# Row maxima of the causal scores in the attention phase: a fused vector add-and-max against a widened mask tile

A Trainium2 kernel in raw Bass, reviewed for correctness before it was run.

## The reference

~~~python
import numpy as np
import jax
import jax.numpy as jnp
def _softmax(x, axis=-1):
    return jax.nn.softmax(x, axis=axis)
def _gelu(x):
    return jax.nn.gelu(x, approximate=True)
def _silu(x):
    return jax.nn.silu(x)
def _sigmoid(x):
    return jax.nn.sigmoid(x)
def _layernorm(x, axis=-1, eps=1e-05):
    m = jnp.mean(x, axis=axis, keepdims=True)
    v = jnp.var(x, axis=axis, keepdims=True)
    return (x - m) / jnp.sqrt(v + eps)
def _scatter_add(tgt, idx, src, axis=0):
    return tgt.at[idx].add(src)
def _segment_sum(src, seg, n):
    return jax.ops.segment_sum(src, seg, n)
kernel_name = 'mk_decoder_preln_d1_seqx_r4_5d173c'
def setup_inputs(seed: int=0):
    np.random.seed(seed)
    _w = jnp.asarray
    def _rec_inputs():
        import jax
        import jax.numpy as jnp
        _rk = jax.random.key(seed)
        x = 7.22e-05 + 1 * jax.random.normal(jax.random.fold_in(_rk, 1), (8, 512, 256), jnp.float32)
        _lenS = 512 - jax.random.randint(jax.random.fold_in(_rk, 7), (8,), 0, max(1, 512 // 4) + 1, jnp.int32)
        _lenS2 = 64 - jax.random.randint(jax.random.fold_in(_rk, 8), (8,), 0, max(1, 64 // 4) + 1, jnp.int32)
        _ctx_1024P = jax.random.normal(jax.random.fold_in(_rk, 11), (8, 16, 256), jnp.float32)
        _ctx_1024c = jax.random.dirichlet(jax.random.fold_in(_rk, 511), 0.3 * jnp.ones((16,), jnp.float32), (8, 64))
        _ctx_1024t = jnp.einsum('bsk,bkd->bsd', _ctx_1024c, _ctx_1024P)
        _ctx_1024t = _ctx_1024t * jax.lax.rsqrt(jnp.mean(jnp.square(_ctx_1024t)) + 1e-12) * 0.953939
        ctx_1024 = 4.13588e-05 + 0.999923 * (_ctx_1024t + 0.3 * jax.random.normal(jax.random.fold_in(_rk, 611), (8, 64, 256), jnp.float32))
        return (x, ctx_1024)
    x, ctx_1024 = _rec_inputs()
    def _L0_attn_setup():
        import jax, jax.numpy as jnp
        import numpy as np
        B, S, E = (4, 512, 256)
        H, KVH = (16, 4)
        D = E // H
        QL, KVL = (64, 32)
        ROPE_BASE = 10000.0
        def _rope(x):
            d = x.shape[-1]
            inv_freq = 1.0 / ROPE_BASE ** (jnp.arange(0, d, 2, dtype=jnp.float32) / d)
            t = jnp.arange(x.shape[1], dtype=jnp.float32)
            freqs = jnp.outer(t, inv_freq)
            cos = jnp.cos(freqs)[None, :, None, :].astype(x.dtype)
            sin = jnp.sin(freqs)[None, :, None, :].astype(x.dtype)
            x1, x2 = (x[..., ::2], x[..., 1::2])
            r1 = x1 * cos - x2 * sin
            r2 = x1 * sin + x2 * cos
            return jnp.stack([r1, r2], axis=-1).reshape(x.shape)
        key = jax.random.key(seed)
        ks = jax.random.split(key, 7)
        s = 0.02
        return {'x': jax.random.normal(ks[0], (B, S, E), dtype=jnp.float32), 'Wqa': jax.random.normal(ks[1], (E, QL), dtype=jnp.float32) * s, 'Wqb': jax.random.normal(ks[2], (QL, E), dtype=jnp.float32) * s, 'Wkva': jax.random.normal(ks[3], (E, KVL), dtype=jnp.float32) * s, 'Wkvb': jax.random.normal(ks[4], (KVL, KVH * D * 2), dtype=jnp.float32) * s, 'Wout': jax.random.normal(ks[5], (E, E), dtype=jnp.float32) * s, 'bout': jax.random.normal(ks[6], (E,), dtype=jnp.float32) * s}
    _L0_attn_all = _L0_attn_setup()
    _L0_attn_in = {k: v for k, v in _L0_attn_all.items() if k in ('Wqa', 'Wqb', 'Wkva', 'Wkvb', 'Wout', 'bout')}
    del _L0_attn_all
    def _L0_xattn_setup():
        import jax, jax.numpy as jnp
        import numpy as np
        DIM = 256
        HEADS = 16
        DIM_HEAD = 64
        INNER = HEADS * DIM_HEAD
        MLP = 1024
        EPS = 1e-05
        def _layernorm(x, g, b):
            mu = jnp.mean(x, axis=-1, keepdims=True)
            var = jnp.mean(jnp.square(x - mu), axis=-1, keepdims=True)
            return (x - mu) * jax.lax.rsqrt(var + EPS) * g + b
        def _l2norm(x):
            n = jnp.sqrt(jnp.sum(jnp.square(x), axis=-1, keepdims=True))
            return x / jnp.maximum(n, 1e-12)
        def _split_heads(x, B, N):
            return x.reshape(B, N, HEADS, DIM_HEAD).transpose(0, 2, 1, 3)
        key = jax.random.key(seed)
        ks = jax.random.split(key, 16)
        B, N = (4, 512)
        s = 0.02
        return {'Q': jax.random.normal(ks[0], (B, N, DIM), jnp.float32), 'K': jax.random.normal(ks[1], (B, N, DIM), jnp.float32), 'V': jax.random.normal(ks[2], (B, N, DIM), jnp.float32), 'wq': jax.random.normal(ks[3], (DIM, INNER), jnp.float32) * s, 'wk': jax.random.normal(ks[4], (DIM, INNER), jnp.float32) * s, 'wv': jax.random.normal(ks[5], (DIM, INNER), jnp.float32) * s, 'wo': jax.random.normal(ks[6], (INNER, DIM), jnp.float32) * s, 'bo': jnp.zeros((DIM,), jnp.float32), 'w1': jax.random.normal(ks[7], (DIM, MLP), jnp.float32) * s, 'b1': jnp.zeros((MLP,), jnp.float32), 'w2': jax.random.normal(ks[8], (MLP, DIM), jnp.float32) * s, 'b2': jnp.zeros((DIM,), jnp.float32), 'ln1_g': jnp.ones((DIM,), jnp.float32), 'ln1_b': jnp.zeros((DIM,), jnp.float32), 'ln2_g': jnp.ones((DIM,), jnp.float32), 'ln2_b': jnp.zeros((DIM,), jnp.float32)}
    _L0_xattn_all = _L0_xattn_setup()
    _L0_xattn_in = {k: v for k, v in _L0_xattn_all.items() if k in ('wq', 'wk', 'wv', 'wo', 'bo', 'w1', 'b1', 'w2', 'b2', 'ln1_g', 'ln1_b', 'ln2_g', 'ln2_b')}
    del _L0_xattn_all
    def _L0_ffn_setup():
        import jax, jax.numpy as jnp
        import numpy as np
        EMB = 256
        FF = 4 * EMB
        def _ternary(w):
            scale = jnp.maximum(jnp.mean(jnp.abs(w)), 1e-08)
            w_t = jnp.clip(jnp.round(w / scale), -1.0, 1.0)
            return w + jax.lax.stop_gradient(w_t - w)
        key = jax.random.key(seed)
        kx, k1, k2, kb1, kb2 = jax.random.split(key, 5)
        x = jax.random.normal(kx, (4, 512, EMB), dtype=jnp.float32)
        lim1 = 1.0 / np.sqrt(EMB)
        lim2 = 1.0 / np.sqrt(FF)
        W1 = jax.random.uniform(k1, (FF, EMB), jnp.float32, -lim1, lim1)
        b1 = jax.random.uniform(kb1, (FF,), jnp.float32, -lim1, lim1)
        W2 = jax.random.uniform(k2, (EMB, FF), jnp.float32, -lim2, lim2)
        b2 = jax.random.uniform(kb2, (EMB,), jnp.float32, -lim2, lim2)
        return {'x': x, 'W1': W1, 'b1': b1, 'W2': W2, 'b2': b2}
    _L0_ffn_all = _L0_ffn_setup()
    _L0_ffn_in = {k: v for k, v in _L0_ffn_all.items() if k in ('W1', 'b1', 'W2', 'b2')}
    del _L0_ffn_all
    return {'x': x, 'ctx_1024': ctx_1024, 'L0_attn_Wqa': _L0_attn_in['Wqa'], 'L0_attn_Wqb': _L0_attn_in['Wqb'], 'L0_attn_Wkva': _L0_attn_in['Wkva'], 'L0_attn_Wkvb': _L0_attn_in['Wkvb'], 'L0_attn_Wout': _L0_attn_in['Wout'], 'L0_attn_bout': _L0_attn_in['bout'], 'L0_xattn_wq': _L0_xattn_in['wq'], 'L0_xattn_wk': _L0_xattn_in['wk'], 'L0_xattn_wv': _L0_xattn_in['wv'], 'L0_xattn_wo': _L0_xattn_in['wo'], 'L0_xattn_bo': _L0_xattn_in['bo'], 'L0_xattn_w1': _L0_xattn_in['w1'], 'L0_xattn_b1': _L0_xattn_in['b1'], 'L0_xattn_w2': _L0_xattn_in['w2'], 'L0_xattn_b2': _L0_xattn_in['b2'], 'L0_xattn_ln1_g': _L0_xattn_in['ln1_g'], 'L0_xattn_ln1_b': _L0_xattn_in['ln1_b'], 'L0_xattn_ln2_g': _L0_xattn_in['ln2_g'], 'L0_xattn_ln2_b': _L0_xattn_in['ln2_b'], 'L0_ffn_W1': _L0_ffn_in['W1'], 'L0_ffn_b1': _L0_ffn_in['b1'], 'L0_ffn_W2': _L0_ffn_in['W2'], 'L0_ffn_b2': _L0_ffn_in['b2']}
def reference(x, ctx_1024, L0_attn_Wqa, L0_attn_Wqb, L0_attn_Wkva, L0_attn_Wkvb, L0_attn_Wout, L0_attn_bout, L0_xattn_wq, L0_xattn_wk, L0_xattn_wv, L0_xattn_wo, L0_xattn_bo, L0_xattn_w1, L0_xattn_b1, L0_xattn_w2, L0_xattn_b2, L0_xattn_ln1_g, L0_xattn_ln1_b, L0_xattn_ln2_g, L0_xattn_ln2_b, L0_ffn_W1, L0_ffn_b1, L0_ffn_W2, L0_ffn_b2):
    import jax
    import jax.numpy as jnp
    def _L0_attn_ref(x, Wqa, Wqb, Wkva, Wkvb, Wout, bout):
        import jax, jax.numpy as jnp
        import numpy as np
        B, S, E = (4, 512, 256)
        H, KVH = (16, 4)
        D = E // H
        QL, KVL = (64, 32)
        ROPE_BASE = 10000.0
        def _rope(x):
            d = x.shape[-1]
            inv_freq = 1.0 / ROPE_BASE ** (jnp.arange(0, d, 2, dtype=jnp.float32) / d)
            t = jnp.arange(x.shape[1], dtype=jnp.float32)
            freqs = jnp.outer(t, inv_freq)
            cos = jnp.cos(freqs)[None, :, None, :].astype(x.dtype)
            sin = jnp.sin(freqs)[None, :, None, :].astype(x.dtype)
            x1, x2 = (x[..., ::2], x[..., 1::2])
            r1 = x1 * cos - x2 * sin
            r2 = x1 * sin + x2 * cos
            return jnp.stack([r1, r2], axis=-1).reshape(x.shape)
        b, s, _ = x.shape
        scale = D ** (-0.5)
        q = (x @ Wqa @ Wqb).reshape(b, s, H, D)
        kv = (x @ Wkva @ Wkvb).reshape(b, s, KVH, D, 2)
        k, v = (kv[..., 0], kv[..., 1])
        q = _rope(q)
        k = _rope(k)
        g = H // KVH
        k = jnp.repeat(k, g, axis=2)
        v = jnp.repeat(v, g, axis=2)
        scores = jnp.einsum('bqhd,bkhd->bhqk', q, k) * scale
        causal = jnp.triu(jnp.ones((s, s), dtype=bool), k=1)
        scores = jnp.where(causal[None, None], -jnp.inf, scores)
        w = jax.nn.softmax(scores, axis=-1)
        out = jnp.einsum('bhqk,bkhd->bqhd', w, v).reshape(b, s, E)
        return out @ Wout + bout
    def _L0_xattn_ref(Q, K, V, wq, wk, wv, wo, bo, w1, b1, w2, b2, ln1_g, ln1_b, ln2_g, ln2_b):
        import jax, jax.numpy as jnp
        import numpy as np
        DIM = 256
        HEADS = 16
        DIM_HEAD = 64
        INNER = HEADS * DIM_HEAD
        MLP = 1024
        EPS = 1e-05
        def _layernorm(x, g, b):
            mu = jnp.mean(x, axis=-1, keepdims=True)
            var = jnp.mean(jnp.square(x - mu), axis=-1, keepdims=True)
            return (x - mu) * jax.lax.rsqrt(var + EPS) * g + b
        def _l2norm(x):
            n = jnp.sqrt(jnp.sum(jnp.square(x), axis=-1, keepdims=True))
            return x / jnp.maximum(n, 1e-12)
        def _split_heads(x, B, N):
            return x.reshape(B, N, HEADS, DIM_HEAD).transpose(0, 2, 1, 3)
        B, Nq, _ = Q.shape
        Nk = K.shape[1]
        Qn = _layernorm(Q, ln1_g, ln1_b)
        Kn = _layernorm(K, ln1_g, ln1_b)
        Vn = _layernorm(V, ln1_g, ln1_b)
        q = _split_heads(Qn @ wq, B, Nq)
        k = _split_heads(Kn @ wk, B, Nk)
        v = _split_heads(Vn @ wv, B, Nk)
        qn = _l2norm(q)
        kn = _l2norm(k)
        attn = jnp.einsum('bhqd,bhkd->bhqk', qn, kn)
        out = jnp.einsum('bhqk,bhkd->bhqd', attn, v)
        out = out.transpose(0, 2, 1, 3).reshape(B, Nq, INNER)
        x = Q + out @ wo + bo
        xn = _layernorm(x, ln2_g, ln2_b)
        h = jax.nn.gelu(xn @ w1 + b1, approximate=False)
        return x + h @ w2 + b2
    def _L0_ffn_ref(x, W1, b1, W2, b2):
        import jax, jax.numpy as jnp
        import numpy as np
        EMB = 256
        FF = 4 * EMB
        def _ternary(w):
            scale = jnp.maximum(jnp.mean(jnp.abs(w)), 1e-08)
            w_t = jnp.clip(jnp.round(w / scale), -1.0, 1.0)
            return w + jax.lax.stop_gradient(w_t - w)
        h = jnp.einsum('bsd,fd->bsf', x, _ternary(W1)) + b1
        h = jax.nn.gelu(h, approximate=False)
        out = jnp.einsum('bsf,df->bsd', h, _ternary(W2)) + b2
        return out
    x = x + _L0_attn_ref(_layernorm(x, axis=-1), L0_attn_Wqa, L0_attn_Wqb, L0_attn_Wkva, L0_attn_Wkvb, L0_attn_Wout, L0_attn_bout)
    x = x + _L0_xattn_ref(_layernorm(x, axis=-1), ctx_1024, ctx_1024, L0_xattn_wq, L0_xattn_wk, L0_xattn_wv, L0_xattn_wo, L0_xattn_bo, L0_xattn_w1, L0_xattn_b1, L0_xattn_w2, L0_xattn_b2, L0_xattn_ln1_g, L0_xattn_ln1_b, L0_xattn_ln2_g, L0_xattn_ln2_b)
    x = x + _L0_ffn_ref(_layernorm(x, axis=-1), L0_ffn_W1, L0_ffn_b1, L0_ffn_W2, L0_ffn_b2)
    return x
_drawn_inputs = setup_inputs
def setup_inputs(seed=0):
    import zlib
    import numpy as np
    out = dict(_drawn_inputs(seed))
    spreads = {'L0_xattn_bo': (0.0, 0.533),
     'L0_xattn_b1': (0.0, 0.557),
     'L0_xattn_b2': (0.0, 0.551),
     'L0_xattn_ln1_g': (1.0, 0.2),
     'L0_xattn_ln1_b': (0.0, 0.367),
     'L0_xattn_ln2_g': (1.0, 0.6),
     'L0_xattn_ln2_b': (0.0, 2.0)}
    factors = {'L0_attn_Wqa': 8.0,
     'L0_attn_Wqb': 8.0,
     'L0_attn_Wkva': 8.0,
     'L0_attn_Wkvb': 8.0,
     'L0_attn_Wout': 8.0,
     'L0_attn_bout': 15.154,
     'L0_ffn_b1': 22.701,
     'L0_ffn_b2': 64.0}
    for name, (base, spread) in spreads.items():
        noise = np.random.default_rng([zlib.crc32(name.encode()), seed]).standard_normal(out[name].shape)
        drawn = base * np.exp(spread * noise) if base else spread * noise
        out[name] = jnp.asarray(drawn.astype(out[name].dtype))
    for name, factor in factors.items():
        out[name] = (out[name] * factor).astype(out[name].dtype)
    return out
~~~

## The kernel before

This version passed the check below.

Parts that the change does not touch are left out, as marked.

~~~python
from contextlib import ExitStack
import numpy as np
import concourse.bass as bass
from concourse import mybir
F32 = mybir.dt.float32
F32R = mybir.dt.float32r
BF16 = mybir.dt.bfloat16
ALU = mybir.AluOpType
ACT = mybir.ActivationFunctionType
AX_X = mybir.AxisListType.X
P = 128
B = 8
S = 512
TT = S // P
E = 256
C = E // P
H = 16
KVH = 4
G = H // KVH
D = E // H
QL = 64
KVL = 32
R = QL + KVL
XH = 16
XD = 64
XI = XH * XD
XT = XI // P
CTX = 64
FT = 1024 // P
EPS = 1e-5
ROPE_BASE = 10000.0
SCALE = float(D) ** -0.5
MASKED = -3.0e38
PAIRS = [(0, 0), (0, 1), (0, 2), (1, 0), (1, 1), (2, 0)]
PARTS = 3
SROWS = len(PAIRS) * D
MROWS = 3
SPLIT = 512
def rope_tables():
# ... lines 40 to 45 left out
    return np.stack([np.tile(cos, (n, 1)), np.tile(sin, (n, 1))]).astype(np.float32)
def causal_mask():
    q = np.arange(P)
    return np.where(q[None, :] <= q[:, None], 0.0, MASKED).astype(np.float32)
def head_selectors():
    spread = np.zeros((XT, P, P), np.float32)
# ... lines 52 to 66 left out
def project_phase(nc, a, scr):
    with ExitStack() as ctx:
        def sb(name, shape, dt):
            return ctx.enter_context(nc.sbuf_tensor("p1_" + name, shape, dt))
        def ps(name, shape):
            return ctx.enter_context(nc.psum_tensor("p1_" + name, shape, F32))
        def sem(name):
            return ctx.enter_context(nc.semaphore("p1_" + name))
        UNITS = 3
        RING = 2 * UNITS
        T0_AT = 3
        NOUT = 3 * 16
        KW = KVH * D
        ident = sb("ident", [P, P], F32)
        wa = sb("wa", [P, C, R], F32)
        wq = sb("wq", [R, E], F32)
# ... lines 83 to 143 left out
        def _(sp):
            sp.wait_ge(zeroed, 2)
            sp.sem_inc(zeroed, -2)
            for dst, src in ((wa[:, :, 0:QL], a["L0_attn_Wqa"].rearrange("(c p) r -> p c r", p=P)),
                             (wa[:, :, QL:R], a["L0_attn_Wkva"].rearrange("(c p) r -> p c r", p=P)),
                             (wq[0:QL, :], a["L0_attn_Wqb"]),
                             (wkv[QL:R, :, :, :].rearrange("r k d z -> r (k d z)"), a["L0_attn_Wkvb"]),
                             (cos[:, :], a["rope"][0]), (sin[:, :], a["rope"][1]), (ident[:, :], a["ident"])):
                sp.dma_start(dst, src).then_inc(loaded, 16)
            def load(b, k):
                sp.dma_start(x[:, k], a["x"][b].rearrange("(t p) f -> p t f", p=P)).then_inc(x_in[k], 16)
# ... lines 155 to 195 left out
        def _(dve):
# ... lines 197 to 206 left out
            for g in range(KVH):
                cols = slice(g * D, (g + 1) * D)
                src = wkv[:, g, :, 0].rearrange("r (n two) -> r n two", two=2)
                dst = wk_swap[:, cols].rearrange("r (n two) -> r n two", two=2)
                nc.vector.tensor_copy(dst[:, :, 0], src[:, :, 1])
                nc.vector.tensor_copy(dst[:, :, 1], src[:, :, 0])
                nc.vector.tensor_copy(wk[:, cols], wkv[:, g, :, 0])
                last = nc.vector.tensor_copy(wv[:, cols], wkv[:, g, :, 1])
# ... lines 215 to 217 left out
            at = 0
            for src, n in ((wq, E), (wq_swap, E), (wk, KW), (wk_swap, KW)):
                nc.vector.tensor_copy(wh[:, at:at + n], src[:, :]).then_inc(dve_step, 1)
                dve.wait_ge(dve_step, 1)
                dve.sem_inc(dve_step, -1)
                last = nc.vector.tensor_tensor(wl[:, at:at + n], src[:, :], wh[:, at:at + n].bitcast(F32), ALU.subtract)
                at += n
            last.then_inc(weights_pe, 1)
# ... lines 226 to 289 left out
        def _(pool):
            def rsqrt(k):
                pool.wait_ge(stats_ready, 1)
                pool.sem_inc(stats_ready, -1)
                nc.gpsimd.tensor_tensor(var[:, k], mv[:, k, :, 1], eps[:, :], ALU.add).then_inc(pool_step, 1)
                pool.wait_ge(pool_step, 1)
                pool.sem_inc(pool_step, -1)
                nc.gpsimd.tensor_tensor(rstd[:, k], var[:, k], minus_half[:, :], ALU.pow).then_inc(rstd_ready, 1)
            def pair(ahead):
                for step in range(RING):
                    rows = P if step % UNITS < 2 else KW
                    pool.wait_ge(turned, 1)
                    pool.sem_inc(turned, -1)
                    nc.gpsimd.tensor_tensor(rot[0:rows, step], xc[0:rows, step], xs[0:rows, step], ALU.add).then_inc(rot_ready, 1)
                    if ahead and step < 2:
                        rsqrt(step)
# ... lines 306 to 365 left out
        def _(pe):
# ... lines 367 to 370 left out
            def transpose_rows(k):
                pe.wait_ge(xn_ready, 1)
                pe.sem_inc(xn_ready, -1)
                for t in range(TT):
                    for c in range(C):
                        last = nc.tensor.transpose(psT[c][:, t * P:(t + 1) * P], xn[:, k, t, c * P:(c + 1) * P], ident[:, :])
                last.then_inc(T_ready, 1)
            def low_rank(k):
# ... lines 379 to 392 left out
                pe.wait_ge(XR_free, 1)
                pe.sem_inc(XR_free, -1)
                for bank, col in ((psX, at), (psR, twin)):
                    out = bank[step % 2][0:rows, :]
                    cols = slice(col, col + rows)
                    nc.tensor.matmul(out, wh[:, cols], lowh[:, k, :], start=True, stop=False)
                    nc.tensor.matmul(out, wl[:, cols], lowh[:, k, :], start=False, stop=False)
                    last = nc.tensor.matmul(out, wh[:, cols], lowl[:, k, :], start=False, stop=True)
                last.then_inc(XR_ready, 1)
            def pair(ahead):
                pe.wait_ge(low_parts, 1)
                pe.sem_inc(low_parts, -1)
                values(0)
                unit(0)
                unit(1)
                unit(2)
                pe.wait_ge(low_parts, 1)
                pe.sem_inc(low_parts, -1)
                values(1)
                unit(3)
                unit(4)
                if ahead:
                    transpose_rows(0)
                unit(5)
                if ahead:
                    pe.wait_ge(xnT_ready, 1)
                    pe.sem_inc(xnT_ready, -1)
                    transpose_rows(1)
                    low_rank(0)
                    pe.wait_ge(xnT_ready, 1)
                    pe.sem_inc(xnT_ready, -1)
                    low_rank(1)
            transpose_rows(0)
            pe.wait_ge(xnT_ready, 1)
            pe.sem_inc(xnT_ready, -1)
            transpose_rows(1)
            low_rank(0)
            pe.wait_ge(xnT_ready, 1)
            pe.sem_inc(xnT_ready, -1)
            low_rank(1)
            with pe.Fori(0, B // 2 - 1):
                pair(True)
            pair(False)
            pe.wait_ge(XR_free, 2)
            pe.sem_inc(XR_free, -2)
            pe.wait_ge(V_free, 1)
            pe.sem_inc(V_free, -1)
def attend_phase(nc, a, scr, splits, split_sems):
    with ExitStack() as ctx:
        def sb(name, shape, dt):
            return ctx.enter_context(nc.sbuf_tensor("p2_" + name, shape, dt))
        def ps(name, shape):
            return ctx.enter_context(nc.psum_tensor("p2_" + name, shape, F32))
        def sem(name):
            return ctx.enter_context(nc.semaphore("p2_" + name))
        AHEAD = 2
        NG = G * TT
        ident = sb("ident", [P, P], F32)
        ident_b = sb("ident_b", [P, P], BF16)
        SB = 3
        mask = sb("mask", [P, P], F32)
        mask_b = sb("mask_b", [P, P], BF16)
        qs = sb("qs", [P, 2, H, S], BF16)
        ks = sb("ks", [P, 2, KVH, S], BF16)
        v = sb("v", [P, 2, KVH, TT, 2 * D], F32)
        mx = sb("mx", [P, H, TT], F32)
        mrem = sb("mrem", [P, NG], F32)
        msplit = sb("msplit", [P, KVH, MROWS, NG], BF16)
        mrows = sb("mrows", [MROWS * NG, KVH, P], BF16)
        widths = [S - P * j for j in range(TT)]
        starts = [G * sum(widths[:j]) for j in range(TT)]
        probs = sb("probs", [P, 2, G * sum(widths)], F32)
        o = sb("o", [P, 2, S], F32)
        stage = [sb(f"stage{i}", [P, SPLIT], F32) for i in range(2)]
        psA = [ps(f"psA{i}", [P, S]) for i in range(4)]
        psS = [ps(f"psS{i}", [P, S]) for i in range(SB)]
        psO = ps("psO", [P, S])
        loaded = sem("loaded")
        minus_set = sem("minus_set")
        consts_pe = sem("consts_pe")
        q_in = [[sem(f"q_in{k}_{g}") for g in range(KVH)] for k in range(2)]
        kv_in = [[sem(f"kv_in{k}_{z}") for z in range(2)] for k in range(2)]
        A_ready = sem("A_ready")
        A_free = sem("A_free")
        maxima_done = sem("maxima_done")
        pool_step = sem("pool_step")
        split_ready = sem("split_ready")
        m_ready = sem("m_ready")
        m_in = [sem(f"m_in{g}") for g in range(KVH)]
        S_ready = sem("S_ready")
        exp_done = sem("exp_done")
        tile_done = sem("tile_done")
        masked = sem("masked")
        O_ready = sem("O_ready")
        o_ready = sem("o_ready")
        o_out = [sem(f"o_out{i}") for i in range(2)]
        EARLY = 2
        SPLIT_BATCHES = -(-(len(splits) - 2 * EARLY) // (KVH * TT // 2))
        OUT_AT = 3
        PV2_AT = 1
        PV0_AT, PV1_AT = 7, 10
        SUNITS = [(0, r, 1) for r in range(G)] + [(1, r, 1) for r in range(G)] + [(2, 0, 2), (2, 2, 2), (3, 0, 4)]
        LAST = [3, 7, 9, 10]
        AUNITS = [(3, 0), (0, 0), (3, 1), (0, 1), (2, 0), (1, 0), (2, 1), (1, 1)]
        ROWS_AT = [0, 1, 2, 3, 4, 6, 7, 8]
        RING = len(SUNITS) + 1
        TURN = 1
        def place(s, turn=True):
            return s + 1 if turn and s >= TURN else s
        block = ctx.enter_context(nc.Block())
        def load_keys(queue, b, k, z):
            two = slice(z * KVH // 2, (z + 1) * KVH // 2)
            row = 0
            for pq in range(PARTS):
                n = sum(p == pq for p, _ in PAIRS)
                rows = slice(row * D, (row + n) * D)
                queue.dma_start(ks[rows, k, two].rearrange("p g t -> p (g t)"),
                                scr["k"][0:n, b, :, two].rearrange("i d g t -> i d (g t)")).then_inc(kv_in[k][z], 16)
                row += n
            queue.dma_start(v[:, k, two].rearrange("p g t n -> p (g t n)"),
                            scr["v"][b].rearrange("p (z n) -> p z n", z=2)[:, z]).then_inc(kv_in[k][z], 16)
        @block.sync
        def _(sp):
            for dst, src in ((ident[:, :], a["ident"]), (mask[:, :], a["mask"])):
                sp.dma_start(dst, src).then_inc(loaded, 16)
            def load_queries(b, k, g):
                heads = slice(g * G, (g + 1) * G)
                row = 0
                for pq in range(PARTS):
                    n = sum(p == pq for p, _ in PAIRS)
                    rows = slice(row * D, (row + n) * D)
                    sp.dma_start(qs[rows, k, heads, :].rearrange("p h t -> p (h t)"),
                                 scr["q"][pq, :, b, heads, :].rearrange("d h t -> d (h t)").unsqueeze(0).broadcast_to([n, D, G * S])
                                 ).then_inc(q_in[k][g], 16)
                    row += n
            def maxima(k, g):
                sp.wait_ge(m_ready, 1)
                sp.sem_inc(m_ready, -1)
                sp.dma_start(qs[SROWS:SROWS + MROWS, k, g * G:(g + 1) * G, :].rearrange("i h t -> i (h t)"), mrows[:, g, :]
                             ).then_inc(m_in[g], 16)
            def store(b, g):
                sp.wait_ge(o_ready, 1)
                sp.sem_inc(o_ready, -1)
                sp.dma_start(scr["o"][b, g], o[:, g % 2, :]).then_inc(o_out[g % 2], 16)
            def refill(b, k, g):
                load_queries(b, k, g)
                if g % 2 == 1:
                    load_keys(sp, b, k, g // 2)
            def batch(b, k, first, more, has_next):
                for g in range(KVH):
                    if g + 1 < KVH:
                        maxima(k, g + 1)
                    elif has_next:
                        maxima(1 - k, 0)
                    if g >= 1:
                        store(b, g - 1)
                        if more:
                            refill(b + 2, k, g - 1)
                    elif not first:
                        store(b - 1, KVH - 1)
                        if has_next:
                            refill(b + 1, 1 - k, KVH - 1)
                    if first and g + 1 < KVH:
                        load_queries(1, 1, g + 1)
            for g in range(KVH):
                load_queries(0, 0, g)
            maxima(0, 0)
            load_queries(1, 1, 0)
            batch(0, 0, True, True, True)
            batch(1, 1, False, True, True)
            with sp.Fori(1, B // 2 - 1) as it:
                for k in range(2):
                    batch(2 * it + k, k, False, True, True)
            batch(B - 2, 0, False, False, True)
            batch(B - 1, 1, False, False, False)
            store(B - 1, KVH - 1)
            for i in range(2):
                sp.wait_ge(o_out[i], 16)
                sp.sem_inc(o_out[i], -16)
        @block.vector
        def _(dve):
            dve.wait_ge(loaded, 2 * 16)
            dve.sem_inc(loaded, -(2 * 16))
            nc.vector.tensor_copy(ident_b[:, :], ident[:, :])
            nc.vector.tensor_copy(mask_b[:, :], mask[:, :]).then_inc(consts_pe, 1)
            nc.vector.memset(ks[SROWS:P, :, :, :], -1.0).then_inc(minus_set, 1)
            def maxima(g):
                for n, (i, rp) in enumerate(AUNITS):
                    for z in range(2):
                        h = g * G + 2 * rp + z
                        dve.wait_ge(A_ready, 1)
                        dve.sem_inc(A_ready, -1)
                        nc.vector.tensor_reduce(mx[:, h, i:i + 1], psA[(2 * n + z) % 4][:, 0:P * (i + 1)], AX_X,
                                                ALU.max).then_inc(A_free, 1)
            with dve.Fori(0, B):
                for g in range(KVH):
                    maxima(g)
                    nc.vector.engine_nop().then_inc(maxima_done, 1)
        @block.gpsimd
        def _(pool):
            def causal(g, j):
                square = probs[:, g % 2, starts[j]:starts[j] + G * widths[j]].rearrange("p (r q) -> p r q", r=G)[:, :, 0:P]
                pool.wait_ge(tile_done, 1)
                pool.sem_inc(tile_done, -1)
                nc.gpsimd.affine_select(square, square, [[0, G], [1, P]], ALU.is_ge, 0.0, base=0, channel_multiplier=-1
                                        ).then_inc(masked, 1)
            def split(g):
                rows = mx[:, g * G:(g + 1) * G, :].rearrange("p h t -> p (h t)")
                hi, mid, low = (msplit[:, g, i, :] for i in range(MROWS))
                pool.wait_ge(maxima_done, 1)
                pool.sem_inc(maxima_done, -1)
                nc.gpsimd.tensor_copy(hi, rows).then_inc(pool_step, 1)
                pool.wait_ge(pool_step, 1)
                pool.sem_inc(pool_step, -1)
                nc.gpsimd.tensor_tensor(mrem[:, :], rows, hi, ALU.subtract).then_inc(pool_step, 1)
                pool.wait_ge(pool_step, 1)
                pool.sem_inc(pool_step, -1)
                nc.gpsimd.tensor_copy(mid, mrem[:, :]).then_inc(pool_step, 1)
                pool.wait_ge(pool_step, 1)
                pool.sem_inc(pool_step, -1)
                nc.gpsimd.tensor_tensor(low, mrem[:, :], mid, ALU.subtract).then_inc(split_ready, 1)
            weight, pieces = weight_splitter(nc, pool, stage, *split_sems, splits)
            done = [0]
            def weights(n):
                for _i in range(n):
                    if done[0] < pieces:
                        weight(done[0])
                        done[0] += 1
            def batch(has_next, some):
                for g in range(KVH):
                    for j in range(TT):
                        causal(g, j)
                        if j == TT - 2 and (g + AHEAD < KVH or has_next):
                            split((g + AHEAD) % KVH)
                        if j in (0, TT - 1):
                            weights(some)
            weights(EARLY)
            split(0)
            weights(EARLY)
            split(1)
            for b in range(SPLIT_BATCHES):
                batch(True, 1)
            with pool.Fori(SPLIT_BATCHES, B - 1):
                batch(True, 0)
            batch(False, 0)
        @block.scalar
        def _(act):
            for k in range(2):
                for z in range(2):
                    load_keys(act, k, k, z)
            for i in range(2):
                act.sem_inc(o_out[i], 16)
            def out(g):
                act.wait_ge(O_ready, 1)
# ... lines 647 to 655 left out
            def batch(first, has_next):
                for g in range(KVH):
                    turn = g + 1 < KVH or has_next
                    for s, (j, r0, n) in enumerate(SUNITS):
# ... lines 660 to 665 left out
                        nc.scalar.activation(probs[:, g % 2, at:at + n * w], psS[place(s, turn) % SB][:, 0:n * w], ACT.Exp,
                                             scale=SCALE).then_inc(exp_done, 1)
                        if s in LAST:
                            act.drain().then_inc(tile_done, 1)
# ... lines 670 to 678 left out
        def _(pe):
            pe.wait_ge(consts_pe, 1)
            pe.sem_inc(consts_pe, -1)
            pe.sem_inc(A_free, 4)
            def score_rows(k, g, unit):
                i, rp = AUNITS[unit]
# ... lines 685 to 691 left out
                for z in range(2):
                    h = g * G + 2 * rp + z
                    bank = psA[(2 * unit + z) % 4]
                    pe.wait_ge(A_free, 1)
                    pe.sem_inc(A_free, -1)
                    nc.tensor.matmul(bank[:, 0:n], qs[0:SROWS, k, h, i * P:(i + 1) * P], ks[0:SROWS, k, g, 0:n],
                                     start=True, stop=False)
                    nc.tensor.matmul(bank[:, n - P:n], ident_b[:, :], mask_b[:, :], start=False, stop=True).then_inc(A_ready, 1)
            def maxima(bank, g):
                pe.wait_ge(split_ready, 1)
# ... lines 702 to 723 left out
            WAITED = (KVH - 1) * RING + place(LAST[1]) + 1
# ... lines 725 to 777 left out
            for j in (2, 3):
                values(1, KVH - 1, j)
            pe.wait_ge(A_free, 4)
            pe.sem_inc(A_free, -4)
def prepare_phase(nc, a, scr, w, cw):
    with ExitStack() as ctx:
        def sb(name, shape, dt):
            return ctx.enter_context(nc.sbuf_tensor("p3_" + name, shape, dt))
        def ps(name, shape):
            return ctx.enter_context(nc.psum_tensor("p3_" + name, shape, F32))
        def sem(name):
            return ctx.enter_context(nc.semaphore("p3_" + name))
        BT = P // CTX
        NTILE = B // BT
        WN = 2048
        KV_BANKS, MN_BANKS = 3, 5
        KINDS = "CKVSTMN"
        C_, K_, V_, S_, T_, M_, N_ = KINDS
        units = [(C_, c) for c in range(C)] + [(S_, 0)]
        units += [(K_, 0, 0), (K_, 0, 1), (V_, 0, 0), (V_, 0, 1)] + [(T_, 0, q) for q in range(4)]
        for t in range(NTILE):
# ... lines 799 to 810 left out
            units += [(N_, t, 1, 2), (N_, t, 1, 3)]
        ident = sb("ident", [P, P], F32)
        ones = sb("ones", [P, P], F32)
        abs_sum = sb("abs_sum", [P, 2], F32)
# ... lines 815 to 897 left out
        def _(sp):
            sp.dma_start(cx[:, :, :], a["ctx_1024"].rearrange("(t b) s f -> (b s) t f", b=BT)).then_inc(cx_in, 16)
            for i, (src, cc, _) in enumerate(terns):
                sp.dma_start(stage[i].rearrange("p (c n) -> p c n", c=cc), src).then_inc(stage_in[i], 16)
                if i == 0:
                    sp.dma_start(wo[:, :, :], a["L0_xattn_wo"].rearrange("(c p) n -> p c n", p=P)).then_inc(wo_in, 16)
            sp.dma_start(sums[:, :], scr["o"].rearrange("b g (r x) t -> (b g r) x t", r=G)[:, D, :]).then_inc(sums_in, 16)
            for t in range(NTILE):
                for z in range(BT):
                    sp.wait_ge(n_ready, 1)
                    sp.sem_inc(n_ready, -1)
                    for part, src in enumerate((nh, nl)):
                        sp.dma_start(scr["n"][BT * t + z, part], src[:, z].rearrange("p t n -> p (t n)").bitcast(F32)
                                     ).then_inc(n_out[z], 16)
                if t == 0:
# ... lines 913 to 921 left out
        def _(pool):
            pool.wait_ge(var_ready, 1)
            pool.sem_inc(var_ready, -1)
            nc.gpsimd.tensor_tensor(var[:, :], mv[:, :, 1], eps[:, :], ALU.add).then_inc(pool_step, 1)
            pool.wait_ge(pool_step, 1)
            pool.sem_inc(pool_step, -1)
# ... lines 928 to 933 left out
        def _(act):
            act.dma_start(ident[:, :], a["ident"]).then_inc(const_in, 16)
            for name, at, n in w["vectors"]:
                act.dma_start(vecs[at:at + n, :], a[name].rearrange("(c p) -> c p", p=P)).then_inc(small_in, 16)
# ... lines 938 to 947 left out
            for u in units:
                tile = bank[u][0]
                if u[0] == C_:
                    c = u[1]
                    act.wait_ge(C_ready, 1)
                    act.sem_inc(C_ready, -1)
                    nc.scalar.activation(cnh[:, c, :], tile[:, :], ACT.Identity, bias=w["ln1_b"][:, c:c + 1], scale=w["ln1_g"][:, c:c + 1])
                    nc.scalar.activation(cnT[:, c, :], tile[:, :], ACT.Identity, bias=w["ln1_b"][:, c:c + 1],
                                         scale=w["ln1_g"][:, c:c + 1]).then_inc(cnT_done, 1)
                    act.drain().then_inc(KV_free, 1)
                elif u[0] == K_:
# ... lines 959 to 1005 left out
        def _(dve):
# ... lines 1007 to 1012 left out
            def key_norms(t):
                dve.wait_ge(k_ready, 1)
                dve.sem_inc(k_ready, -1)
                stepped(nc.vector.tensor_reduce(n2[:, :], heads(k2[:, :]), AX_X, ALU.add))
                if t + 1 < NTILE:
                    nc.vector.engine_nop().then_inc(k2_free, 1)
                nc.vector.tensor_scalar(n2[:, :], n2[:, :], 1e-24, None, ALU.max).then_inc(n2_ready, 1)
            def normalise_keys(t):
                dve.wait_ge(rn_ready, 1)
# ... lines 1022 to 1024 left out
            def ternary(tile, i, cc, nn):
                dve.wait_ge(total, 1)
                dve.sem_inc(total, -1)
                stepped(nc.vector.tensor_scalar(thr[:, :], tile[:, 0:1], 1.0 / (cc * nn * P), 1e-8, ALU.mult, ALU.max))
                nc.vector.engine_nop().then_inc(MN_free, 1)
                nc.vector.tensor_scalar(nthr[:, :], thr[:, :], -0.5, None, ALU.mult)
# ... lines 1031 to 1053 left out
            for u in units:
# ... lines 1055 to 1065 left out
                elif u[0] == T_:
# ... lines 1067 to 1074 left out
                    if i == 0:
                        dst, src = w["t1"][:, :, 2 * q * P:(2 * q + 2) * P], tile[:, :].rearrange("p (c n) -> p c n", c=C)
                    else:
                        dst, src = w["t2"][:, 2 * q:2 * q + 2, :], tile[:, :].rearrange("p (t n) -> p t n", t=2)
                    nc.vector.tensor_copy(dst, src).then_inc(MN_free, 1)
                elif u[0] == M_:
                    _, t, z, i = u
# ... lines 1082 to 1109 left out
        def _(pe):
# ... lines 1111 to 1113 left out
            pe.sem_inc(small_in, -(16 * len(w["vectors"])))
            nc.tensor.transpose(psMN[MN_BANKS - 1][:, 0:w["ncols"]], vecs[0:w["ncols"], :], ident[0:w["ncols"], 0:w["ncols"]]
                                ).then_inc(cols_ready, 1)
            for u in units:
# ... lines 1118 to 1122 left out
                if u[0] == C_:
# ... lines 1124 to 1127 left out
                    for t in range(NTILE):
                        last = nc.tensor.transpose(tile[:, t * P:(t + 1) * P], cx[:, t, c * P:(c + 1) * P], ident[:, :])
                    last.then_inc(C_ready, 1)
                elif u[0] in (K_, V_):
# ... lines 1132 to 1150 left out
                elif u[0] == T_:
# ... lines 1152 to 1156 left out
                    for y in range(2):
                        for c in range(C):
                            if i == 0:
                                dst, src = tile[:, (c * 2 + y) * P:(c * 2 + y + 1) * P], raw[:, 2 * q + y, c * P:(c + 1) * P]
                            else:
                                dst, src = tile[:, (y * 2 + c) * P:(y * 2 + c + 1) * P], raw[:, c, (2 * q + y) * P:(2 * q + y + 1) * P]
                            last = nc.tensor.transpose(dst, src, ident[:, :])
                    last.then_inc(ternT_ready, 1)
                elif u[0] == M_:
# ... lines 1166 to 1177 left out
                elif u[0] == N_:
# ... lines 1179 to 1185 left out
                    for y in range(2):
                        x = 2 * i + y
                        dst = tile[:, y * E:(y + 1) * E]
                        nc.tensor.matmul(dst, bdh[:, x, :], woh[:, x, :], start=True, stop=False)
                        nc.tensor.matmul(dst, bdh[:, x, :], wol[:, x, :], start=False, stop=False)
                        last = nc.tensor.matmul(dst, bdl[:, x, :], woh[:, x, :], start=False, stop=True)
                    last.then_inc(N_ready, 1)
            pe.wait_ge(KV_free, KV_BANKS)
# ... lines 1194 to 1196 left out
def mix_phase(nc, a, scr, w, out):
    with ExitStack() as ctx:
        def sb(name, shape, dt):
            return ctx.enter_context(nc.sbuf_tensor("p4_" + name, shape, dt))
        def ps(name, shape):
            return ctx.enter_context(nc.psum_tensor("p4_" + name, shape, F32))
        def sem(name):
            return ctx.enter_context(nc.semaphore("p4_" + name))
        LAG = 3
        SQ = 6
        Q, M, X, T = "query", "mlp", "cross", "ternary"
        M_PAIR, A_PAIR, X_PAIR, T_PAIR = 0, 1, 0, 1
# ... lines 1209 to 1211 left out
        NORMS_AT = 3
        POOL_FROM = 3
        def order(back, front):
            kinds = ([Q] if front else []) + ([M] if back else []) + ([X] if front else []) + ([T] if back else [])
            return [(kind, m) for kind in kinds for m in range(XT)]
        ident = sb("ident", [P, P], F32)
        eps = sb("eps", [P, TT], F32)
        mhalf = sb("mhalf", [P, TT], F32)
# ... lines 1220 to 1295 left out
        def _(sp):
# ... lines 1297 to 1324 left out
            load_x(0)
            sp.dma_start(ident[:, :], a["ident"]).then_inc(const_in, 16)
            for i, name in enumerate(bias_rows):
                for row in (0, 32):
# ... lines 1329 to 1345 left out
        def _(pool):
# ... lines 1347 to 1350 left out
            def rsqrt(mv, var, rstd, var_ready, rs_ready):
                pool.wait_ge(var_ready, 1)
                pool.sem_inc(var_ready, -1)
                then(var[:, :], mv[:, :, 1], eps[:, :], ALU.add)
                nc.gpsimd.tensor_tensor(rstd[:, :], var[:, :], mhalf[:, :], ALU.pow).then_inc(rs_ready, 1)
            def rsqrt_twice():
                pool.wait_ge(var1_ready, 1)
                pool.sem_inc(var1_ready, -1)
                then(var1[:, :], mv1[:, :, 1], eps[:, :], ALU.add)
                then(rstd1[:, :], var1[:, :], mhalf[:, :], ALU.pow)
                then(var1[:, :], rstd1[:, :], rstd1[:, :], ALU.mult)
                then(var1[:, :], var1[:, :], mv1[:, :, 1], ALU.mult)
                then(var1[:, :], var1[:, :], eps[:, :], ALU.add)
                then(var1[:, :], var1[:, :], mhalf[:, :], ALU.pow)
                nc.gpsimd.tensor_tensor(both1[:, :], var1[:, :], rstd1[:, :], ALU.mult).then_inc(rs1_ready, 1)
# ... lines 1366 to 1369 left out
            def round_(back, front, more):
                if front:
                    pool.wait_ge(q0_ready, 1)
                    pool.sem_inc(q0_ready, -1)
                    if back:
                        pool.wait_ge(base_free, 1)
                        pool.sem_inc(base_free, -1)
                    nc.gpsimd.tensor_tensor(base[:, :, :], x1[:, :, :], q0[:, :, :], ALU.add).then_inc(base_ready, 1)
                if back:
                    rsqrt(mv3, var3, rstd3, var3_ready, rs3_ready)
# ... lines 1380 to 1395 left out
        def _(act):
# ... lines 1397 to 1411 left out
            def affine(hi, g, b, c):
                act.wait_ge(T_ready, 1)
                act.sem_inc(T_ready, -1)
                nc.scalar.activation(feat[:, c, :], psT[:, :], ACT.Identity, bias=b[:, c:c + 1], scale=g[:, c:c + 1])
                nc.scalar.activation(hi[:, c, :], psT[:, :], ACT.Identity, bias=b[:, c:c + 1], scale=g[:, c:c + 1]).then_inc(z_done, 1)
            def plain(c):
                act.wait_ge(T_ready, 1)
# ... lines 1419 to 1465 left out
        def _(dve):
# ... lines 1467 to 1470 left out
            def prepare_o():
# ... lines 1472 to 1475 left out
                nc.vector.tensor_tensor(ol[:, :, :], o[:, :, :], oh[:, :, :].bitcast(F32), ALU.subtract).then_inc(o_parts, 1)
            def add_rows(dst, pair, src):
                for i in range(2):
                    rows = slice(2 * i, 2 * i + 2)
                    last = nc.vector.tensor_tensor(dst[:, rows, :].rearrange("p t n -> p (t n)"), psY[2 * pair + i][:, :],
                                                   src[:, rows, :].rearrange("p t n -> p (t n)"), ALU.add)
                return last
            def moments(src):
                for t in range(TT):
                    last = nc.vector.bn_stats(stats[:, t], src[:, t, :])
                return last
            def aggregate(mv, var_ready):
                for t in range(TT):
                    last = nc.vector.bn_aggr(mv[:, t, :], stats[:, t])
                last.then_inc(var_ready, 1)
            def normalise(dst, src, mv, rstd, tiles):
                for t in tiles:
                    last = nc.vector.tensor_scalar(dst[:, t, :], src[:, t, :], mv[:, t, 0:1], rstd[:, t:t + 1],
                                                   ALU.subtract, ALU.mult)
                return last
# ... lines 1496 to 1507 left out
            def inverse_norms():
                dve.wait_ge(norm_ready, 1)
                dve.sem_inc(norm_ready, -1)
                stepped(nc.vector.tensor_scalar(n2[:, :], n2[:, :], 1e-12, None, ALU.max))
                stepped(nc.vector.reciprocal(n2[:, :], n2[:, :]))
                stepped(nc.vector.tensor_copy(rh[:, :], n2[:, :]))
                nc.vector.scalar_tensor_tensor(out=rs[:, :], in0=rh[:, :].bitcast(F32), scalar=minus, in1=n2[:, :],
                                               op0=ALU.mult, op1=ALU.add).then_inc(rn_ready, 1)
            def scaled(s, m):
                dve.wait_ge(s_ready, 1)
# ... lines 1518 to 1681 left out
        def _(pe):
# ... lines 1683 to 1696 left out
            def rows_of(pair, hi, lo, whi, wlo, k, last_k):
                for t in range(TT):
                    toks = slice(t * P, (t + 1) * P)
                    dst = psY[2 * pair + t // 2][:, (t % 2) * E:(t % 2 + 1) * E]
                    terms = [(hi, whi), (lo, whi)] + ([(hi, wlo)] if wlo is not None else [])
                    for i, (xx, ww) in enumerate(terms):
                        last = nc.tensor.matmul(dst, xx[:, toks], ww[:, k, :], start=False,
                                                stop=(last_k and t % 2 == 1 and i == len(terms) - 1))
                return last
            def transpose_rows(c):
                for t in range(TT):
                    last = nc.tensor.transpose(psT[:, t * P:(t + 1) * P], z[:, t, c * P:(c + 1) * P], ident[:, :])
                last.then_inc(T_ready, 1)
            def z_first():
# ... lines 1711 to 1842 left out
def decoder_block(nc, a, out):
    def dram(name, shape, dt=F32):
        return nc.dram_tensor(name, shape, dt).ap()
# ... lines 1846 to 1849 left out
    with ExitStack() as ctx:
        w = mixing_weights(nc, ctx)
        stage_in = [ctx.enter_context(nc.semaphore(f"split_stage_in{i}")) for i in range(2)]
        split_sems = (stage_in, *(ctx.enter_context(nc.semaphore(f"split_{part}_done")) for part in ("hi", "lo")))
# ... lines 1854 to 1858 left out
def mixing_weights(nc, ctx):
    def sb(name, shape, dt):
        return ctx.enter_context(nc.sbuf_tensor("w_" + name, shape, dt))
# ... lines 1862 to 1878 left out
def context_weights(nc, ctx):
    return {name: tuple(ctx.enter_context(nc.sbuf_tensor(f"c_{name}_{part}", [P, k, n], F32R)) for part in ("hi", "lo"))
# ... lines 1881 to 1917 left out
_INS = ["x", "ctx_1024", "L0_attn_Wqa", "L0_attn_Wqb", "L0_attn_Wkva", "L0_attn_Wkvb", "L0_attn_Wout", "L0_attn_bout",
# ... lines 1919 to 1921 left out
def kernel(**inputs):
# ... lines 1923 to 1928 left out
    given["rope"] = rope_tables()
    given["ident"] = _np.eye(P, dtype=_np.float32)
    given["mask"] = causal_mask()
    given["selectors"] = head_selectors()
    arrays, args = {}, {}
    for name, array in given.items():
        arrays[f"in_{name}_dram"] = array
        args[name] = nc.dram_tensor(f"in_{name}_dram", array.shape, _mybir.dt.from_np(array.dtype), kind="ExternalInput").ap()
    out = nc.dram_tensor("out_0_dram", (B, S, E), F32, kind="ExternalOutput").ap()
# ... lines 1938 to 1941 left out
~~~

## The change

The attention phase needs the maximum of each causal score row before the exponentials. This version computes it with one vector `tensor_tensor_reduce` per score tile, which adds an SBUF mask to the PSUM scores and reduces with max into `mx`. The mask tile is widened to 512 columns, zeros in front and the triangular block in the last 128, so the slice `mask[:, P * (3 - i):]` fits every tile width. The elementwise result goes to a scratch tile, `junk`.

~~~diff
--- before.py
+++ after.py
@@ -449,9 +449,10 @@
         NG = G * TT
         ident = sb("ident", [P, P], F32)
         ident_b = sb("ident_b", [P, P], BF16)
         SB = 3
-        mask = sb("mask", [P, P], F32)
+        mask = sb("mask", [P, S], F32)
+        junk=sb("junk",[P,S],F32)
         mask_b = sb("mask_b", [P, P], BF16)
         qs = sb("qs", [P, 2, H, S], BF16)
         ks = sb("ks", [P, 2, KVH, S], BF16)
         v = sb("v", [P, 2, KVH, TT, 2 * D], F32)
@@ -512,9 +513,9 @@
             queue.dma_start(v[:, k, two].rearrange("p g t n -> p (g t n)"),
                             scr["v"][b].rearrange("p (z n) -> p z n", z=2)[:, z]).then_inc(kv_in[k][z], 16)
         @block.sync
         def _(sp):
-            for dst, src in ((ident[:, :], a["ident"]), (mask[:, :], a["mask"])):
+            for dst, src in ((ident[:, :], a["ident"]), (mask[:, 384:512], a["mask"])):
                 sp.dma_start(dst, src).then_inc(loaded, 16)
             def load_queries(b, k, g):
                 heads = slice(g * G, (g + 1) * G)
                 row = 0
@@ -573,18 +574,19 @@
         def _(dve):
             dve.wait_ge(loaded, 2 * 16)
             dve.sem_inc(loaded, -(2 * 16))
             nc.vector.tensor_copy(ident_b[:, :], ident[:, :])
-            nc.vector.tensor_copy(mask_b[:, :], mask[:, :]).then_inc(consts_pe, 1)
+            nc.vector.memset(mask[:,0:384],0.0)
+            nc.vector.tensor_copy(mask_b[:, :], mask[:, 384:512]).then_inc(consts_pe, 1)
             nc.vector.memset(ks[SROWS:P, :, :, :], -1.0).then_inc(minus_set, 1)
             def maxima(g):
                 for n, (i, rp) in enumerate(AUNITS):
                     for z in range(2):
                         h = g * G + 2 * rp + z
                         dve.wait_ge(A_ready, 1)
                         dve.sem_inc(A_ready, -1)
-                        nc.vector.tensor_reduce(mx[:, h, i:i + 1], psA[(2 * n + z) % 4][:, 0:P * (i + 1)], AX_X,
-                                                ALU.max).then_inc(A_free, 1)
+                        nc.vector.tensor_tensor_reduce(out=junk[:, 0:P * (i + 1)], in0=psA[(2 * n + z) % 4][:, 0:P * (i + 1)], in1=mask[:, P * (3 - i):],
+                             scale=1.0, scalar=MASKED, op0=ALU.add, op1=ALU.max, accum_out=mx[:, h, i:i + 1]).then_inc(A_free, 1)
             with dve.Fori(0, B):
                 for g in range(KVH):
                     maxima(g)
                     nc.vector.engine_nop().then_inc(maxima_done, 1)
~~~

## The check

The check is the build for the chip, then a run in the instruction-level simulator with its race detector on. The run must end, and the outputs must be finite and agree with the reference within bounds. The ways it can end:

A. it passes
B. a data race: two accesses to the same memory (SBUF, PSUM or DRAM) that nothing orders, a PSUM bank conflict among them
C. a semaphore race: a wait that different increments can meet, or an increment or clear that is not ordered with a wait and can change what the wait sees
D. deadlock or hang: instructions wait on each other for ever, whether the build finds the cycle, the simulator stops, or the run times out
E. NaN or inf turns up in an output or on the way
F. wrong values: finite, but they differ from the reference by more than the check allows
G. a read of memory that was never written or still holds another tile's data, or an access out of bounds
H. the build refuses the kernel: no space, an operand or instruction that the hardware rules do not allow, or a check of the builder such as low-precision accumulation
I. the chip stops the program with an error

## The review, before the run

**Numerics of the masked sum (least trusted).** The vector engine now adds `in1=mask[:, P * (3 - i):]` to the score bank. The tensor engine still masks that same bank: `nc.tensor.matmul(bank[:, n - P:n], ident_b[:, :], mask_b[:, :], start=False, stop=True)`. The diff leaves this line alone, so the mask is applied twice.

`MASKED` is -3.0e38, and in bf16 `mask_b` holds about -3.004e38. A masked element of `psA` is therefore about -3.004e38 plus a score that vanishes in rounding. Adding -3.0e38 again gives about -6.0e38. The largest finite fp32 is 3.4028e38, and VectorE computes internally in fp32 according to the Trainium skill's VectorE page, so the sum is -inf.

The first unit is `AUNITS[0] = (3, 0)`. It reads `psA[0][:, 0:512]` against `mask[:, 0:512]`, so row 0, column 385 of `junk` is already -inf. Each tile writes 128*127/2 = 8128 such values.

The maximum survives: the diagonal has mask 0, so every row keeps a finite candidate and `mx` equals the old result. Nothing reads `junk`. The outputs would be right, but the instruction writes infinities into SBUF. A simulator that requires finite results from each instruction stops at the first one. The old code applied the mask once and stayed finite.

**Slices and shapes.** For i = 0..3, `mask[:, P * (3 - i):]` has 128, 256, 384 or 512 columns, equal to `psA[...][:, 0:P * (i + 1)]`. The triangular block at 384:512 always meets the last 128 score columns. Safe.

**Mask initialisation.** The DMA fills `mask[:, 384:512]` and the memset fills `mask[:,0:384]`; these are disjoint and together cover the tile. `loaded` still receives 2*16. `mask_b` copies the DMA part after that wait.

**Memset to vector read.** The memset precedes the copy carrying `.then_inc(consts_pe, 1)`. The tensor engine waits on `consts_pe` before any score matmul, and each reduction waits on `A_ready`. The existing `ident_b` copy relies on the same in-order completion. Safe.

**`junk` reuse.** Every reduction overwrites `junk` from column 0, and the `A_ready` wait does not prove that the previous reduction has finished. Both writers are VectorE instructions in one FIFO queue and nothing reads the tile. A detector that wants a semaphore for a same-engine write after write could object, so a small doubt remains.

**PSUM banks and semaphores.** Each step takes one `A_ready` and gives one `A_free`, as before: 16 per group, 64 per batch. The four-bank ring `psA[(2 * n + z) % 4]` and the initial `A_free` of 4 are unchanged. The release sits on the instruction that reads the bank, so the tensor engine cannot overwrite it early. No new wait exists that could deadlock or be met by a wrong increment.

**`mx` handover.** `engine_nop().then_inc(maxima_done, 1)` still follows the last reduction on the same engine. The accumulator writes the same `[P, 1]` column as before.

**Operand rules.** One input is in PSUM and one in SBUF. The Trainium skill's PSUM page allows at most one PSUM tensor input, so this is legal. All tensors are fp32 and start at partition 0. The builder's acceptance of `tensor_tensor_reduce` with add and max, and the back end's support for it, cannot be settled from the visible code.

**Space.** `mask` grows by 1.5 KiB and `junk` adds 2 KiB per partition. The phase's own tiles came to about 95 KiB. The persistent weight tiles are in omitted lines, but against roughly 208 KiB usable the extra 3.5 KiB probably fits.

Chances: A 22%, B 8%, C 1%, D 1%, E 56%, F 2%, G 1%, H 8%, I 1%.

Forecast: E

## The result

The version failed with a data race.

~~~text
RaceCondition: Single-core race (core 0)
WRITE(p2_junk) without proper synchronization with prior op WRITE(p2_junk) which is DVE instruction #268, but this WRITE is only synchronized with DVE instructions through #266.
Prior Instruction I-1490 : DVE TENSOR_TENSOR_REDUCE_ADD_MAX out=[dt.float32@p2_junk_set:[[512, 128], [1, 512]], dt.float32@p2_mx_set+3:[[64, 128], [1, 1]]] in=[dt.float32@p2_psA0_set:[[512, 128], [1, 512]], dt.float32@p2_mask_set:[[512, 128], [1, 512]], -300000000000000000000000000000000000000, 1] isa_opcode=174 verify=True op_name=TENSOR_TENSOR_REDUCE_ADD_MAX rd1_en=True subdim=0 shape=CustomDveShape.TTSS imm2=0.0 row=1 perf_max=0 stateful=False 
Current Instruction I-1493 : DVE TENSOR_TENSOR_REDUCE_ADD_MAX out=[dt.float32@p2_junk_set:[[512, 128], [1, 512]], dt.float32@p2_mx_set+7:[[64, 128], [1, 1]]] in=[dt.float32@p2_psA1_set:[[512, 128], [1, 512]], dt.float32@p2_mask_set:[[512, 128], [1, 512]], -300000000000000000000000000000000000000, 1] isa_opcode=174 verify=True op_name=TENSOR_TENSOR_REDUCE_ADD_MAX rd1_en=True subdim=0 shape=CustomDveShape.TTSS imm2=0.0 row=1 perf_max=0 stateful=False 
~~~

## The repair

A later version passed the same check. Against the failing version:

~~~diff
--- before.py
+++ after.py
@@ -578,19 +578,19 @@
             nc.vector.memset(mask[:,0:384],0.0)
             nc.vector.tensor_copy(mask_b[:, :], mask[:, 384:512]).then_inc(consts_pe, 1)
             nc.vector.memset(ks[SROWS:P, :, :, :], -1.0).then_inc(minus_set, 1)
             def maxima(g):
                 for n, (i, rp) in enumerate(AUNITS):
                     for z in range(2):
                         h = g * G + 2 * rp + z
                         dve.wait_ge(A_ready, 1)
                         dve.sem_inc(A_ready, -1)
-                        nc.vector.tensor_tensor_reduce(out=junk[:, 0:P * (i + 1)], in0=psA[(2 * n + z) % 4][:, 0:P * (i + 1)], in1=mask[:, P * (3 - i):],
+                        nc.vector.tensor_tensor_reduce(out=psA[(2 * n + z) % 4][:, 0:P * (i + 1)], in0=psA[(2 * n + z) % 4][:, 0:P * (i + 1)], in1=mask[:, P * (3 - i):],
                              scale=1.0, scalar=MASKED, op0=ALU.add, op1=ALU.max, accum_out=mx[:, h, i:i + 1]).then_inc(A_free, 1)
             with dve.Fori(0, B):
                 for g in range(KVH):
                     maxima(g)
                     nc.vector.engine_nop().then_inc(maxima_done, 1)
         @block.gpsimd
         def _(pool):
             def causal(g, j):
                 square = probs[:, g % 2, starts[j]:starts[j] + G * widths[j]].rearrange("p (r q) -> p r q", r=G)[:, :, 0:P]
@@ -691,20 +691,19 @@
                     pe.wait_ge(q_in[k][g], 16 * PARTS)
                     pe.sem_inc(q_in[k][g], -(16 * PARTS))
                 n = P * (i + 1)
                 for z in range(2):
                     h = g * G + 2 * rp + z
                     bank = psA[(2 * unit + z) % 4]
                     pe.wait_ge(A_free, 1)
                     pe.sem_inc(A_free, -1)
                     nc.tensor.matmul(bank[:, 0:n], qs[0:SROWS, k, h, i * P:(i + 1) * P], ks[0:SROWS, k, g, 0:n],
-                                     start=True, stop=False)
-                    nc.tensor.matmul(bank[:, n - P:n], ident_b[:, :], mask_b[:, :], start=False, stop=True).then_inc(A_ready, 1)
+                                     start=True, stop=True).then_inc(A_ready, 1)
             def maxima(bank, g):
                 pe.wait_ge(split_ready, 1)
                 pe.sem_inc(split_ready, -1)
                 nc.tensor.matmul(bank[0:MROWS * NG, 0:P], msplit[:, g].rearrange("p i x -> p (i x)"), ident_b[:, :],
                                  start=True, stop=True).then_inc(S_ready, 1)
             def score_cols(bank, k, g, s):
                 j, r0, n = SUNITS[s]
                 w = widths[j]
                 key = ks[0:SROWS + MROWS, k, g, j * P:(j + 1) * P]
~~~

## Which parts matter

Each of these was run through the same check:

- only the part of the repair at lines 587 to 587 (from `nc.vector.tensor_tensor_reduce(out=junk[:, 0:P * (i + 1)], in0=psA[(2 `) of the failing version: passed the check
- only the part of the repair at lines 700 to 701 (from `start=True, stop=False)`) of the failing version: failed with a data race, as before

## Why

**The fault.** All score-tile reductions write their elementwise result to the same scratch tile, starting at column 0: `out=junk[:, 0:P * (i + 1)]`. Within a group, no wait orders one such write after the one before it.

The only wait in the loop body is `dve.wait_ge(A_ready, 1)`. The tensor engine raises `A_ready` when it has filled a score bank, and before filling one it takes a unit of `A_free`. It starts with `pe.sem_inc(A_free, 4)`, so the first four banks are filled on initial credits. The fifth tile is the first that needs an increment from a reduction. In general, the k-th `A_ready` proves that reduction k-4 and those before it have finished. Within a group, it says nothing about reductions k-1, k-2 and k-3, and all three wrote `junk`.

The message shows the earliest such pair in a group. The prior instruction reads `p2_psA0` and writes `p2_mx_set+3`, which is h=0, i=3. The current one reads `p2_psA1` and writes `p2_mx_set+7`, which is h=1, i=3, since each head takes TT = 4 columns. They are the z=0 and z=1 reductions of `AUNITS[0] = (3, 0)` in group 0. Both write all 512 columns of `p2_junk`. The second is synchronized "only" through #266, while the first is #268. Sharing the vector queue does not count as an order for the detector.

The old `tensor_reduce` had no such write. Its only output was `mx[:, h, i:i + 1]`, a different column for each tile of a trip.

**The repair.** The line that matters sends the elementwise output back into `out=psA[(2 * n + z) % 4][:, 0:P * (i + 1)]`, the bank that the instruction reads. Two writes to one bank are four tiles apart. Between them stand the reduction's own `.then_inc(A_free, 1)`, the tensor engine's wait on `A_free`, its matmul with `start=True`, and the vector engine's wait on `A_ready`. A group has 16 tiles, a multiple of four, so the rotation also holds across groups and trips. That line alone passed the check. It is a real cure: the write now sits in a buffer whose reuse was already ordered.

The other part removes the tensor engine's mask matmul and moves `.then_inc(A_ready, 1)` to the score matmul. Alone it failed with the same data race, so it has nothing to do with the fault. It removes one of the two applications of the mask. `junk` stays allocated and is no longer written.

**Infinities.** The run with only the `out=` line keeps both masks. Plain fp32 arithmetic then gives about -6.0e38, hence -inf, in masked elements of `psA`, yet that run passed. Double masking is therefore not what fails this check, at least when the result lands in PSUM.

**Not settled.** Which instruction #266 is, and whether the simulator really forms -inf there, cannot be read from the output. Rotating four scratch tiles with `(2 * n + z) % 4` should also satisfy the detector by the same count; not run.

## On a chip

Probably only the checker objects: `junk` is new in this change, the changed lines only write it, and no instruction reads it, so the order in which two reductions write it cannot reach `mx` or an output. This rests on the code; no chip run is shown.

## The review in hindsight

The review stood on the fault and stepped past it. Under `junk` reuse it wrote that "the `A_ready` wait does not prove that the previous reduction has finished", which is exactly the missing order. It then set this aside with "Both writers are VectorE instructions in one FIFO queue and nothing reads the tile" and gave B 8%. It leaned on queue order and on the tile being unread, and left only "a small doubt" that a detector could want a semaphore for a same-engine write after write.

The printed code pointed the other way. `project_phase` puts `.then_inc(dve_step, 1)` and `dve.wait_ge(dve_step, 1)` between dependent vector instructions, and `split` does the same on GpSimd with `pool_step`. These guard reads after writes, yet they show that queue order alone was not relied on there. The old loop needed no such wait because each reduction of a trip wrote its own `mx` column. Counting the four initial `A_free` credits would have shown up to three unordered predecessors for each write.

The step to E also went wrong. The overflow arithmetic is sound as fp32, but "A simulator that requires finite results from each instruction stops at the first one" was a supposition: the list of endings names inf "on the way", but nothing printed says that every instruction's result is tested. The run with both masks kept and only the `out=` line changed passed.

## What to carry to other kernels

When a fused instruction brings a mandatory elementwise output, treat that throwaway output as a buffer like any other: find what orders each write to it with the previous one, on the same engine too. Count the initial credits of a ring: with four, a wait proves that the user four turns back is done and says nothing of the three after it, so the ring's waits do not order a single scratch tile beside it. Writing the unwanted result into the ring slot already held can give it the ring's order; check that nothing still needs the slot's contents, that the slot's release proves the writing instruction complete, and that the write obeys the rules of that memory. For a tile that is read, a missing same-engine wait can be worse than a report: the Trainium skill's VectorE page records stale same-engine reads after writes on trn2 when no semaphore stands between two consecutive instructions.
